# A change to a kernel

A Trainium2 kernel in raw Bass. Each change is traced through the code before it is run; then its result is given, and at the end why.

## The inputs

From the reference program:

~~~python
kernel_name = 'mk_decoder_preln_d1_seqx_r8_3a9c43'
~~~

The reference program's inputs, by name, type and shape:

~~~text
x: float32 [16, 128, 256]
ctx_2048: float32 [16, 128, 256]
L0_attn_Wq: float32 [256, 256]
L0_attn_Wk: float32 [256, 64]
L0_attn_Wv: float32 [256, 64]
L0_attn_Wo: float32 [256, 256]
L0_attn_head_scales: float32 [8]
L0_xattn_time_decay: float32 [256]
L0_xattn_time_first: float32 [256]
L0_ffn_w_gate: float32 [1024, 256]
L0_ffn_w_up: float32 [1024, 256]
L0_ffn_w_down: float32 [256, 1024]
~~~

## The kernel

This version passes the check below. Parts that the changes do not touch are left out, as marked.

~~~python
from contextlib import ExitStack
import numpy as np
import concourse.bass as bass
from concourse import mybir
F32 = mybir.dt.float32
F32R = mybir.dt.float32r
BF16 = mybir.dt.bfloat16
ALU = mybir.AluOpType
ACT = mybir.ActivationFunctionType
AX = mybir.AxisListType
P = 128
NB = 16
C = 256
KC = C // P
H, KVH, DH = 8, 2, 32
REP = H // KVH
# ... lines 17 to 27 left out
NP = NB // 2
TOK = 2 * P
T1 = P + 1
# ... lines 31 to 33 left out
def need(eng, sem, count):
    if count <= 0:
        return
    eng.wait_ge(sem, count)
def spread(ap, axis, n):
    ap = ap.unsqueeze(axis)
    shape = list(ap.shape)
    shape[axis] = n
    return ap.broadcast_to(shape)
def upto(count, n):
# ... lines 44 to 62 stand in the diff
        def sb(name, shape, dt=F32):
            return ctx.enter_context(nc.sbuf_tensor(name, shape, dt))
        def two(name, shape, dt=F32):
            return [sb(f"{name}{p}", shape, dt) for p in range(2)]
        def sem(name):
            return ctx.enter_context(nc.semaphore(name))
        bank = [ctx.enter_context(nc.psum_tensor(f"bank{i}", [P, 512], F32)) for i in range(2)]
# ... lines 70 to 104 left out
        decay = sb("decay", [P, KC * T1])
# ... lines 106 to 127 left out
        with ExitStack() as ph:
# ... lines 129 to 176 left out
            e_in = sa("b_e_in", [P, KC * T1])
            ev_in = sa("b_ev_in", [P, KC * T1])
            e_now = sa("b_e_now", [P, KC * P])
            ev_now = sa("b_ev_now", [P, KC * P])
            sum_e = sa("b_sum_e", [P, KC * T1])
            sum_ev = sa("b_sum_ev", [P, KC * T1])
            num = sa("b_num", [P, KC * P])
            dnm = sa("b_dnm", [P, KC * P])
            lnb = sa("b_ln", [P, KC * P])
            invb = sa("b_inv", [P, KC * P])
            y = sa("b_y", [P, KC * P])
            seg = lambda a, n: a[:, :].rearrange("c (s t) -> c s t", s=KC, t=n)
            lnd = sa("a_lnd", [P, REP * P])
            inv = sa("a_inv", [P, REP * P])
# ... lines 191 to 200 left out
            names = ("st6 mv ve rstd xn t1 xT proj rot qk v hi lo dq dir tq qT s mx rows mrow grow stk hl cmx ghl "
                     "rab gm gd sT nm es geo eg pd pn vn ln inv att wo x1").split()
            A = {n: sem(f"sa_{n}") for n in names}
            names = "carry st6 eps mv ve rstd xn kt e en ev evn se sev num dnm ln inv y yt x2".split()
# ... lines 205 to 216 left out
        yo = two("c_yo", [P, C])
# ... lines 218 to 239 left out
        hx = [wide[:, 0, 0:512]] + [bank[1]] * (NP - 1)
        turn_qs = [wide[:, 0, 512:1024]] + [bank[0]] * (NP - 1)
# ... lines 242 to 245 left out
        names = ("st6 eps mv mneg shift ve rstd xn t x3T hx am amc rcp qs rs fac qm qb dg ts qT srow g u z sl h bf hi lo had "
                 "am2 r2 rcp2 qs2 os qm2 t2 q2T dn yo").split()
        D = {n: sem(f"sc_{n}") for n in names}
        s_y = [sem(f"s_y{i}") for i in range(2)]
        with ExitStack() as ph:
# ... lines 251 to 257 left out
            def _(sp):
# ... lines 259 to 280 left out
                def load(u, p):
                    need(sp, B["ev"], u - 1)
                    need(sp, B["evn"], u - 1)
# ... lines 284 to 291 left out
                for u in range(NP):
                    for i in range(2):
                        sp.wait_ge(D["yo"], 2 * u + i + 1)
                        sp.dma_start(out[2 * u + i, :, :], yo[i][:, :]).then_inc(s_y[i], 16)
                for i in range(2):
                    sp.wait_ge(s_y[i], 16 * NP)
            @block.gpsimd
            def _(pool):
# ... lines 300 to 306 left out
                def normal(u, p):
                    need(pool, D["xn"], 2 * (u - 1))
                    need(pool, D["ve"], u + 1)
                    need(pool, D["mneg"], u + 1)
                    nc.gpsimd.tensor_tensor(c_rstd[p][:, :], c_ve[p][:, :], neg_half[:, 0:2], ALU.pow).then_inc(D["rstd"], 1)
                    need(pool, D["rstd"], u + 1)
                    nc.gpsimd.tensor_tensor(shift[p][:, :], mneg[p][:, :], c_rstd[p][:, :], ALU.mult).then_inc(D["shift"], 1)
                def scales(u, p):
                    need(pool, D["rs"], u + 1)
                    need(pool, D["ts"], u - 1)
                    nc.gpsimd.tensor_tensor(dg[p][:, :].rearrange("t (i s) -> t i s", i=2), spread(ident[:, :], 1, 2),
                                            spread(rs[p][:, :], 2, P), ALU.mult).then_inc(D["dg"], 1)
                def body(f, m, b, c, d):
                    if f is not None:
# ... lines 321 to 325 left out
                        nc.gpsimd.tensor_tensor(qk[p][:, :], rot_c[p][:, :], rot_s[p][:, :], ALU.add).then_inc(A["qk"], 1)
# ... lines 327 to 330 left out
                    if c is not None:
# ... lines 332 to 334 left out
                        need(pool, B["sev"], u - 1)
                        need(pool, B["e"], KC * (u + 1))
                        nc.gpsimd.tensor_tensor(seg(ev_in[p], T1)[:, :, 1:T1], seg(e_in[p], T1)[:, :, 1:T1], v,
                                                ALU.mult).then_inc(B["ev"], 1)
                        need(pool, B["num"], u - 1)
                        need(pool, B["en"], KC * (u + 1))
                        nc.gpsimd.tensor_tensor(seg(ev_now[p], P), seg(e_now[p], P), v, ALU.mult).then_inc(B["evn"], 1)
# ... lines 342 to 351 left out
                        nc.gpsimd.tensor_tensor(brstd[p][:, :], bve[p][:, :], neg_half[:, 0:1], ALU.pow).then_inc(B["rstd"], 1)
                def low(u, p, j):
                    if j == 0:
                        need(pool, D["had"], 2 * (u - 1))
                    need(pool, D["hi"], 4 * u + j + 1)
# ... lines 357 to 363 stand in the diff
                    if m is not None:
                        low(*m, 1)
                    if f is not None:
                        scales(*f)
                    if m is not None:
                        low(*m, 2)
                    if m is not None:
                        low(*m, 3)
                def attention(r):
                    if r == NB + 1:
                        scales(0, 0)
# ... lines 375 to 380 stand in the diff
                nc.scalar.preload_act_table_set("natural_log_exp_and_others")
                act.wait_ge(s_init, 19)
                def ternary(n):
                    act.wait_ge(s_wq, 3)
                    raw = w_raw_all[:, bass.ts(n, PIECE)]
                    nc.scalar.activation(raw, raw, ACT.Identity, scale=w_inv[:, bass.ds(n, 1)],
# ... lines 387 to 400 left out
                def scale2(u, p, i):
                    need(act, D["qs2"], 2 * u + i + 1)
                    need(act, D["t2"], 2 * (u - 1) + i + 1)
                    nc.scalar.activation(qm2[i][:, :], wide[:, 1 + i, :], ACT.Identity,
                                         scale=qs2[p][:, i:i + 1], bias=round_c[:, :]).then_inc(D["qm2"], 1)
# ... lines 406 to 409 left out
                def normed(u, p):
                    need(act, D["shift"], u + 1)
                    need(act, D["t"], u - 1)
                    if u < 2:
                        act.wait_ge(s_tern, PIECES - 2 + u)
                    for i in range(2):
                        nc.scalar.activation(c_xn[p][:, i, :], x_res[:, 2 * u + i, :], ACT.Identity,
                                             scale=c_rstd[p][:, i:i + 1], bias=shift[p][:, i:i + 1]).then_inc(D["xn"], 1)
                def turned(u, p):
                    need(act, D["t"], u + 1)
                    need(act, D["hx"], u - 1)
                    nc.scalar.copy(x3T[p][:, :], c_turn[:, :]).then_inc(D["x3T"], 1)
                def rounded(u, p):
                    need(act, D["qs"], u + 1)
                    need(act, D["qb"], u - 1)
                    for i in range(2):
                        nc.scalar.activation(qm[p][:, i * C:(i + 1) * C], hx[u][:, i * C:(i + 1) * C], ACT.Identity,
                                             scale=qs[p][:, i:i + 1], bias=round_c[:, :]).then_inc(D["qm"], 1)
# ... lines 428 to 436 left out
                def decays(u, p):
# ... lines 438 to 440 left out
                    need(act, B["se"], u - 1)
                    need(act, B["ev"], u - 1)
                    need(act, B["dnm"], u - 1)
                    need(act, B["evn"], u - 1)
                    for k in range(KC):
                        nc.scalar.activation(seg(e_in[p], T1)[:, k, 1:T1], kt[:, k * P:k * P + P], ACT.Exp,
                                             bias=guard_n[:, k:k + 1]).then_inc(B["e"], 1)
                    for k in range(KC):
                        nc.scalar.activation(seg(e_now[p], P)[:, k, 1:P], kt[:, k * P + 1:k * P + P], ACT.Exp,
                                             bias=first_g[:, k:k + 1]).then_inc(B["en"], 1)
                def geometric_weights(u, p):
# ... lines 452 to 457 stand in the diff
                        need(act, A["t1"], u + 1)
                        need(act, A["proj"], u - 1)
                        nc.scalar.copy(xT[p][:, :], turn[:, 0:C]).then_inc(A["xT"], 1)
                    if b is not None and b[0] < NB - 1:
                        geometric_weights(*b)
# ... lines 463 to 476 left out
                        nc.scalar.copy(v_now[p][:, :], v_in[p][:, :]).then_inc(A["vn"], 1)
                    if f is not None:
                        u, p = f
                        need(act, A["rot"], 3 * (u + 1))
                        if u == 4:
# ... lines 482 to 495 stand in the diff
                        need(act, A["tq"], u - 1)
                        nc.scalar.copy(split_q[p][:, :].rearrange("t (h s d) -> t h s d", h=H, s=2)[:, :, 0, :],
                                       qk[p][:, 0:H * DH].rearrange("t (h d) -> t h d", h=H)).then_inc(A["hi"], 1)
                        nc.scalar.copy(split_k[p][:, 0:512 // 2].rearrange("t (g r d) -> t g r d", g=KVH, r=4),
                                       spread(qk[p][:, H * DH:QKW].rearrange("t (g d) -> t g d", g=KVH), 2, 4)).then_inc(A["hi"], 1)
                    if b is not None:
                        u, p = b
                        need(act, A["pd"], u + 1)
                        need(act, A["inv"], u - 1)
                        nc.scalar.activation(lnd[p][:, :], pv_den[:, :], ACT.Ln).then_inc(A["ln"], 1)
# ... lines 506 to 511 stand in the diff
                        decays(*c)
                    if m is not None:
                        u, p = m
                        need(act, A["nm"], u + 1)
                        need(act, A["pn"], u - 1)
                        nc.scalar.activation(e_s[p][:, :], scoresT[:, :], ACT.Exp, scale=SCALE).then_inc(A["es"], 1)
                    if m is not None and m[0] == NB - 1:
                        geometric_weights(*m)
                    if f is not None:
# ... lines 521 to 528 left out
                        if u == 2:
                            act.wait_ge(s_dld, 2 * 16)
                            nc.scalar.activation(decay_w[:, :], decay_in[:, :], ACT.Exp).then_inc(s_dcy, 1)
                            act.wait_ge(s_dcy, 1)
                            nc.scalar.activation(decay_e[:, :], decay_w[:, :], ACT.Exp, scale=-1.0).then_inc(s_dcy, 1)
                        if 1 <= u <= 3:
                            n = u - 1
                            act.wait_ge(s_ffld[n], 16)
                            if n:
                                act.wait_ge(s_wabs, n)
                            nc.scalar.activation(w_junk, w_raw[n][:, :], ACT.Abs,
                                                 accum_out=w_abs[:, n:n + 1]).then_inc(s_wabs, 1)
# ... lines 541 to 553 stand in the diff
                    if m is not None:
                        high(*m, 1)
                    if m is not None:
                        silu(*m, 2)
                    if b is not None:
                        turned2(*b, 1)
                    if f is not None:
                        rounded(*f)
                    if h is not None:
                        scale2(*h, 0)
                    if m is not None:
                        high(*m, 2)
                    if m is not None:
                        silu(*m, 3)
                    if f is not None:
                        channels(*f)
                    if h is not None:
                        turned2(*h, 0)
# ... lines 572 to 579 stand in the diff
                    if r == NB - 1:
                        normed(0, 0)
                    if r == NB:
# ... lines 583 to 589 stand in the diff
                pe.wait_ge(s_idn, 16)
                def gate_up(u, p, j):
                    if j == 0:
                        need(pe, D["qT"], u + 1)
                        need(pe, D["srow"], u + 1)
# ... lines 595 to 604 left out
                def hadamard(u, p, i, half):
                    need(pe, D["hi"], 4 * u + 2 * half + 2)
                    need(pe, D["lo"], 4 * u + 2 * half + 2)
                    if half == 0:
                        need(pe, B["en"], KC * NB)
# ... lines 610 to 629 left out
                def turn_x(u, p):
                    need(pe, D["xn"], 2 * (u + 1))
                    need(pe, D["srow"], u)
                    need(pe, A["att"], NB - 2 if u == 0 else NB)
                    for k in range(KC):
                        for i in range(2):
                            at = (2 * k + i) * P
                            mm = nc.tensor.transpose(c_turn[:, at:at + P], c_xn[p][:, i, k * P:k * P + P], ident[:, :])
                    mm.then_inc(D["t"], 1)
                def transformed(u, p):
                    need(pe, D["x3T"], u + 1)
                    if u == 0:
                        pe.wait_ge(s_cst, 4)
                        need(pe, A["grow"], NB)
                    else:
                        need(pe, D["qm"], 2 * u)
                        need(pe, D["yo"], 2 * (u - 3))
                        need(pe, A["x1"], NB)
                        need(pe, B["x2"], NB - 2 + max(0, min(u - 2, 2)))
                    for i in range(2):
                        for k in range(KC):
                            mm = nc.tensor.matmul(hx[u][:, i * C:(i + 1) * C], x3T[p][:, (2 * k + i) * P:(2 * k + i + 1) * P],
                                                  had256[:, k, :], start=(k == 0), stop=(k == KC - 1))
                    mm.then_inc(D["hx"], 1)
                def turned_back(u, p):
                    need(pe, D["qb"], u + 1)
                    need(pe, D["yo"], 2 * (u - 3) + 1)
                    for k in range(KC):
                        for i in range(2):
                            at = (2 * k + i) * P
                            nc.tensor.transpose(turn_q[u][:, at:at + P], qb[p][:, i * C + k * P:i * C + k * P + P], ident_b[:, :])
                    need(pe, D["dg"], u + 1)
                    nc.tensor.matmul(turn_s[u], ones[:, :], dg[p][:, :], start=True, stop=True).then_inc(D["ts"], 1)
                def idle_work(dst, n):
                    for _ in range(n):
                        nc.tensor.matmul(dst[:, 0:P], ones[:, :], ones[:, :], start=True, stop=True)
                def context_out(u, p):
                    need(pe, B["y"], u + 1)
                    if u >= NB - 2:
                        need(pe, D["yo"], 2 * (u - NB + 1))
                        need(pe, D["qm"], 2 * (u - NB + 5))
                    need(pe, A["ln"], upto(u + 3, NB))
                    need(pe, A["x1"], upto(u + 2, NB))
                    need(pe, B["x2"], u)
                    for k in range(KC):
                        mm = nc.tensor.transpose(yt[:, k * P:k * P + P], y[p][:, k * P:k * P + P], ident[:, :])
                    mm.then_inc(B["yt"], 1)
                def keys(u, p):
                    need(pe, B["xn"], u + 1)
                    need(pe, A["eg"], upto(u + 2, NB))
                    need(pe, B["en"], KC * u)
# ... lines 681 to 683 left out
                def geometric(u, p):
                    need(pe, A["eg"], u)
                    need(pe, B["en"], KC * (u - 1))
# ... lines 687 to 696 left out
                def body(f, m, b, c, d):
                    if m is not None and m[0] == NB - 1:
                        turn_x(0, 0)
# ... lines 700 to 802 left out
                    if f is not None:
# ... lines 804 to 808 left out
                        need(pe, A["mx"], u)
                        need(pe, A["stk"], u)
                        for j, sp in enumerate([split_q[p]] * 4 + [split_k[p]] * 4):
                            mm = nc.tensor.transpose(scores[:, j * P:j * P + P].bitcast(F32R),
                                                     sp[:, (j % 4) * P:(j % 4) * P + P], ident_r[:, :])
# ... lines 814 to 819 stand in the diff
                            pe.wait_ge(s_wox, REP)
                        need(pe, A["att"], u + 1)
                        need(pe, A["ln"], u + 1)
                        for i in range(REP):
# ... lines 824 to 848 stand in the diff
                        if f is None:
                            need(pe, D["srow"], NP)
                            need(pe, D["yo"], 2 * b[0] - 1)
                        project_down(*b, 0)
                    if h is not None:
                        hadamard(*h, 1, 0)
                    if m is not None:
                        gate_up(*m, 3)
                    if f is not None:
                        turned_back(*f)
                    if h is not None:
                        turn2(*h, 0)
                        hadamard(*h, 1, 1)
                    if b is not None:
                        need(pe, D["qm"], 2 * (done if f is None else done + 1))
                        need(pe, D["yo"], 2 * b[0])
                        project_down(*b, 1)
                def attention(r):
                    body(*slots(r, NB, 5))
                    if r == NB:
                        transformed(0, 0)
                def pair(r):
                    if r in (3, 4):
                        context_out(NB - 5 + r, (r + 1) % 2)
                    feed(*slots(r, NP, 4))
                woven(attention, pair)
            @block.vector
            def _(dve):
# ... lines 877 to 888 left out
                for p in range(2):
                    nc.vector.memset(seg(e_in[p], T1)[:, :, 0:1], 0.0).then_inc(s_b0, 1)
                    nc.vector.memset(seg(ev_in[p], T1)[:, :, 0:1], 0.0).then_inc(s_b0, 1)
                    nc.vector.memset(seg(e_now[p], P)[:, :, 0:1], 1.0).then_inc(s_b0, 1)
                def statistics(g):
# ... lines 894 to 900 left out
                    nc.vector.tensor_scalar(ve[:, 4 * g:4 * g + 4], mv[:, 4 * g:4 * g + 4, 1], LN_EPS, None,
                                            ALU.add).then_inc(A["ve"], 1)
# ... lines 903 to 905 left out
                def gated(u, p, j):
                    two_ = lambda a: a.rearrange("c (m t) -> c m t", m=2)
                    if j == 0:
                        need(dve, D["srow"], u + 1)
                    need(dve, D["g"], 4 * u + j + 1)
                    if u == 0:
                        dve.wait_ge(s_cst, 4)
                        dve.wait_ge(s_wox, REP)
                    need(dve, D["sl"], 4 * u + j - 1)
                    nc.vector.scalar_tensor_tensor(out=two_(z[j % 2][:, :]), in0=two_(gate), scalar=w_scale[:, 0:1],
                                                   in1=spread(s_row[p][:, :], 1, 2), op0=ALU.mult, op1=ALU.mult).then_inc(D["z"], 1)
                def hidden(u, p, j):
                    n = 4 * u + j
                    need(dve, D["sl"], n + 1)
                    need(dve, D["u"], n + 1)
                    need(dve, D["bf"], 2 * (n - 1))
                    nc.vector.tensor_tensor(hh[j % 2][:, :], up, sl[j % 2][:, :], ALU.mult).then_inc(D["h"], 1)
                    need(dve, D["h"], n + 1)
                    need(dve, D["hi"], n - 1)
                    need(dve, D["lo"], n - 1)
                    lo, hi = hh[j % 2][:, 0:TOK], hh[j % 2][:, TOK:2 * TOK]
                    nc.vector.tensor_tensor(hb[j % 2][:, 0:TOK], lo, hi, ALU.add).then_inc(D["bf"], 1)
                    nc.vector.tensor_tensor(hb[j % 2][:, TOK:2 * TOK], lo, hi, ALU.subtract).then_inc(D["bf"], 1)
# ... lines 929 to 934 left out
                def factors(u, p, i):
# ... lines 936 to 940 left out
                    nc.vector.tensor_scalar(r2[p][:, c], am2[p][:, c], fac[:, bass.ds(n, 1)], Q_EPS,
                                            ALU.mult, ALU.max).then_inc(D["r2"], 1)
# ... lines 943 to 945 left out
                    need(dve, D["yo"], n - 3 + 2 * i)
                    nc.vector.tensor_scalar(os_[p][:, c], r2[p][:, c], w_scale[:, 2:3], 1.0 / 127.0,
                                            ALU.mult, ALU.mult).then_inc(D["os"], 1)
                    need(dve, D["rcp2"], n + 1)
                    need(dve, D["qm2"], n - 3 + 2 * i)
                    nc.vector.scalar_tensor_tensor(out=qs2[p][:, c], in0=rcp2[p][:, c], scalar=127.0, in1=fac[:, bass.ds(n, 1)],
                                                   op0=ALU.mult, op1=ALU.mult).then_inc(D["qs2"], 1)
                def residual(u, p, i):
# ... lines 954 to 956 left out
                    nc.vector.scalar_tensor_tensor(out=yo[i][:, :], in0=down[i], scalar=os_[p][:, i:i + 1],
                                                   in1=x_res[:, 2 * u + i, :], op0=ALU.mult, op1=ALU.add).then_inc(D["yo"], 1)
                def pair_stats(u, p):
                    need(dve, B["x2"], 2 * u + 2)
                    need(dve, D["mv"], 2 * (u - 1))
                    for i in range(2):
                        nc.vector.bn_stats(c_st6[p][:, i, :], x_res[:, 2 * u + i, :]).then_inc(D["st6"], 1)
                    need(dve, D["rstd"], u - 1)
                    need(dve, D["xn"], 2 * (u - 1))
                    need(dve, D["st6"], 2 * (u + 1))
                    nc.vector.memset(c_ve[p][:, :], LN_EPS).then_inc(D["eps"], 1)
                    for i in range(2):
                        nc.vector.bn_aggr(c_mv[p][:, i, :], c_st6[p][:, i, :]).then_inc(D["mv"], 1)
                    need(dve, D["eps"], u + 1)
                    need(dve, D["mv"], 2 * (u + 1))
                    nc.vector.tensor_scalar(mneg[p][:, :], c_mv[p][:, :, 0], -1.0, None, ALU.mult).then_inc(D["mneg"], 1)
                    nc.vector.tensor_tensor(c_ve[p][:, :], c_mv[p][:, :, 1], c_ve[p][:, :], ALU.add).then_inc(D["ve"], 1)
                def pair_scale(u, p):
                    need(dve, D["hx"], u + 1)
                    need(dve, D["amc"], u - 1)
                    nc.vector.tensor_reduce(am[p][:, :], hx[u].rearrange("t (i c) -> t i c", i=2), AX.X, ALU.max,
                                            apply_absolute_value=True).then_inc(D["am"], 1)
                    need(dve, D["am"], u + 1)
                    need(dve, D["rs"], u - 1)
                    nc.vector.tensor_scalar(amc[p][:, :], am[p][:, :], Q_EPS, None, ALU.max).then_inc(D["amc"], 1)
                    need(dve, D["amc"], u + 1)
                    nc.vector.reciprocal(rcp[p][:, :], amc[p][:, :]).then_inc(D["rcp"], 1)
                    need(dve, D["rcp"], u + 1)
                    need(dve, D["qm"], 2 * (u - 1))
                    nc.vector.tensor_scalar(qs[p][:, :], rcp[p][:, :], 127.0, None, ALU.mult).then_inc(D["qs"], 1)
                    need(dve, D["dg"], u - 1)
                    need(dve, D["fac"], u - 1)
                    nc.vector.tensor_scalar(rs[p][:, :], amc[p][:, :], 1.0 / 127.0, None, ALU.mult).then_inc(D["rs"], 1)
                    need(dve, D["rs"], u + 1)
                    nc.vector.tensor_scalar(fac[:, bass.ts(u, 2)], rs[p][:, :], w_scale[:, 1:2], None, ALU.mult).then_inc(D["fac"], 1)
                def context_now(u, p):
                    need(dve, B["num"], u + 1)
                    need(dve, B["inv"], u + 1)
                    need(dve, B["yt"], u)
                    nc.vector.tensor_tensor(y[p][:, :], num[p][:, :], invb[p][:, :], ALU.mult).then_inc(B["y"], 1)
                def context_add(u, p):
# ... lines 998 to 1014 stand in the diff
                        need(dve, B["kt"], u - 1)
                        nc.vector.tensor_scalar(bxn[p][:, :], x_res[:, u, :], bmv[p][:, 0:1], brstd[p][:, :],
                                                ALU.subtract, ALU.mult).then_inc(B["xn"], 1)
                    if m is not None:
                        u, p = m
                        need(dve, A["s"], u + 1)
                        need(dve, A["rows"], u - 1)
# ... lines 1022 to 1038 stand in the diff
                        need(dve, A["qk"], u - 1)
                        nc.vector.tensor_tensor(rot_c[p][:, :], pj[:, 0:QKW], cos_t[:, :], ALU.mult).then_inc(A["rot"], 1)
                        half = lambda a: a.rearrange("t (h s d) -> t h s d", h=NQK, s=2)
                        for s in range(2):
                            nc.vector.tensor_tensor(half(rot_s[p][:, :])[:, :, s, :], half(pj[:, 0:QKW])[:, :, 1 - s, :],
                                                    half(sin_t[:, :])[:, :, s, :], ALU.mult).then_inc(A["rot"], 1)
                        if u == 4:
                            nc.vector.tensor_scalar(w_scale[:, :], bank[1][:, PW:PW + 3], 1.0 / (P * NW), Q_EPS,
                                                    ALU.mult, ALU.max).then_inc(s_wq, 1)
# ... lines 1048 to 1056 left out
                    if m is not None:
                        u, p = m
                        need(dve, A["cmx"], u + 1)
                        nc.vector.tensor_tensor(ra[p][:, :], g_row[p][0:8, :], cmax[p][0:8, :], ALU.mult).then_inc(A["rab"], 1)
                        nc.vector.tensor_tensor(rb[p][:, :], g_row[p][32:40, :], cmax[p][32:40, :], ALU.mult).then_inc(A["rab"], 1)
# ... lines 1062 to 1082 left out
                    if m is not None:
# ... lines 1084 to 1087 left out
                        nc.vector.tensor_tensor(*diagonal(p), ALU.mult).then_inc(A["gd"], 1)
                    if b is not None:
                        u, p = b
                        need(dve, A["pn"], u + 1)
                        need(dve, A["inv"], u + 1)
                        need(dve, A["wo"], u)
# ... lines 1094 to 1099 stand in the diff
                        need(dve, A["dir"], u - 1)
                        qv = qk[p][:, :].rearrange("t (h d) -> t h d", h=NQK)
                        signed = dirs[:, :].rearrange("t (s h d) -> t s h d", s=2, h=H)
                        dv = dq[p][:, :].rearrange("t (a s h d) -> t a s h d", a=2, s=2, h=H)
                        nc.vector.tensor_tensor(dv[:, 0], spread(qv[:, 0:H, 0:3], 1, 2), signed, ALU.mult).then_inc(A["dq"], 1)
                        for g in range(KVH):
                            r = slice(g * REP, (g + 1) * REP)
                            nc.vector.tensor_tensor(dv[:, 1, :, r, :], spread(spread(qv[:, H + g, 0:3], 1, REP), 1, 2),
                                                    signed[:, :, r, :], ALU.mult).then_inc(A["dq"], 1)
# ... lines 1109 to 1111 left out
                        nc.vector.tensor_reduce(proj_v[p], dv, AX.X, ALU.add).then_inc(A["dir"], 1)
                    if e is not None and e[0] == 2:
                        dve.wait_ge(s_wold, 4 * KVH * 16)
                        nc.vector.tensor_scalar(head_mix[0:64, :], hs_in[0:64, :], -1.0, 1.0, ALU.mult, ALU.add).then_inc(s_mix, 1)
                        nc.vector.tensor_copy(head_mix[64:P, :], hs_in[64:P, :]).then_inc(s_mix, 1)
                        dve.wait_ge(s_mix, 2)
                        for i, h in enumerate((0, 2, 1, 3)):
                            nc.vector.tensor_scalar(w_o[:, i, :], w_o_raw[:, h, :], head_mix[:, h:h + 1], None,
                                                    ALU.mult).then_inc(s_wox, 1)
# ... lines 1121 to 1129 left out
                    if e is not None:
# ... lines 1131 to 1134 left out
                        nc.vector.tensor_scalar(xn[p][:, :], x_res[:, u, :], mv[:, u, 0:1], rstd[:, bass.ds(u, 1)],
                                                ALU.subtract, ALU.mult).then_inc(A["xn"], 1)
# ... lines 1137 to 1147 left out
                    if b is not None:
# ... lines 1149 to 1151 left out
                        nc.vector.tensor_tensor(x_res[:, u, :], x_res[:, u, :], wo_o, ALU.add).then_inc(A["x1"], 1)
                    if e is not None and e[0] == 3:
                        dve.wait_ge(s_dld, 2 * 16)
                        nc.vector.tensor_scalar(guard[:, :], first_in[:, :], 0.0, None, ALU.max).then_inc(s_grd, 1)
                        nc.vector.memset(decay[:, :], 0.0).then_inc(s_grd, 1)
                        dve.wait_ge(s_grd, 2)
                        nc.vector.tensor_scalar(guard_n[:, :], guard[:, :], -1.0, None, ALU.mult).then_inc(s_grd, 1)
                        nc.vector.tensor_tensor(first_g[:, :], first_in[:, :], guard[:, :], ALU.subtract).then_inc(s_grd, 1)
                        dve.wait_ge(s_dcy, 2)
                        for k in range(KC):
                            nc.vector.tensor_scalar(decay[:, k * T1 + 1:(k + 1) * T1],
                                                    ones[:, :],
                                                    decay_e[:, k:k + 1], None, ALU.mult).then_inc(s_grd, 1)
                    if b is not None:
# ... lines 1166 to 1172 left out
                        need(dve, B["xn"], u - 1)
                        need(dve, B["st6"], u + 1)
                        nc.vector.memset(bve[p][:, :], LN_EPS).then_inc(B["eps"], 1)
                        nc.vector.bn_aggr(bmv[p][:, :], bst6[p][:, :]).then_inc(B["mv"], 1)
                        need(dve, B["eps"], u + 1)
# ... lines 1178 to 1183 stand in the diff
                        pair_stats(*f)
                    if m is not None:
                        hidden(*m, 0)
                    if f is not None and f[0] in (3, 4):
                        context_add(NB - 5 + f[0], (f[0] + 1) % 2)
                    if m is not None:
                        gated(*m, 1)
                    if b is not None:
                        factors(*b, 1)
                    if m is not None:
                        hidden(*m, 1)
                    if h is not None:
                        largest(*h, 0)
                    if m is not None:
                        gated(*m, 2)
                    if f is not None:
                        pair_scale(*f)
                    if h is not None:
                        factors(*h, 0)
                    if m is not None:
                        hidden(*m, 2)
                    if b is not None:
                        residual(*b, 0)
                    if m is not None:
                        gated(*m, 3)
                        hidden(*m, 3)
                    if h is not None:
                        largest(*h, 1)
                    if b is not None:
                        residual(*b, 1)
                def attention(r):
                    if r == NB - 3:
                        pair_stats(0, 0)
# ... lines 1217 to 1224 stand in the diff
    f = (pos * inv[None, :]).astype(np.float32)
    cos, sin = np.cos(f).astype(np.float32), np.sin(f).astype(np.float32)
    tri = np.arange(P)
    signs = np.array([[a, b, c] for a in (1.0, -1.0) for b in (1.0, -1.0) for c in (1.0, -1.0)], np.float32)
    dirs = (signs / np.sqrt(3.0)).astype(np.float32)
# ... lines 1230 to 1277 left out
~~~

## The check

Each version is built for the chip and then run in the instruction-level simulator with its race detector on. The run must end, and the outputs must be finite and agree with the reference within bounds. A version can fail by a data race, a semaphore race, a deadlock, NaN or inf, wrong values, a read of memory that it has not written, or a refusal by the build. The simulator fills memory that was never written with NaN and refuses most reads of bytes that still belong to an earlier tile.

## Change 1, to the kernel above

~~~diff
--- before.py
+++ after.py
@@ -44,19 +44,14 @@
     return min(count, n)
 def slots(r, n, stages):
     return [(r - s, (r - s) % 2) if 0 <= r - s < n else None for s in range(stages)]
-def woven(attention, pair, late=None):
-    for r in range(NB + 2):
+def woven(attention, pair, finish=None):
+    for r in range(NB + 3):
         attention(r)
     pair(1)
-    attention(NB + 2)
     pair(2)
-    if late:
-        late(NB - 2)
-    attention(NB + 3)
-    pair(3)
-    if late:
-        late(NB - 1)
-    for r in range(4, NP + 3):
+    if finish:
+        finish()
+    for r in range(3, NP + 3):
         pair(r)
 def decoder_layer(nc, t, out):
     with ExitStack() as ctx:
@@ -357,7 +352,7 @@
                     nc.gpsimd.tensor_tensor(h_lo[p][:, j::FQ, :], hb[j % 2][:, :].rearrange("c (m t) -> c m t", m=2),
                                             h_hi[p][:, j::FQ, :].bitcast(F32), ALU.subtract).then_inc(D["lo"], 1)
                 def feed(f, m, h, b):
-                    if f is not None:
+                    if f is not None and f[0] > 1:
                         normal(*f)
                     if m is not None:
                         low(*m, 0)
@@ -375,6 +370,8 @@
                     if r == NB - 1:
                         normal(0, 0)
                     body(*slots(r, NB, 5))
+                    if r == NB + 1:
+                        normal(1, 1)
                 woven(attention, lambda r: feed(*slots(r, NP, 4)))
             @block.scalar
             def _(act):
@@ -452,6 +449,13 @@
                     need(act, A["geo"], u + 1)
                     need(act, A["pn"], u - 1)
                     nc.scalar.activation(e_g[p][:, :], geo[:, :], ACT.Exp).then_inc(A["eg"], 1)
+                def context_inverse(u, p):
+                    need(act, B["dnm"], u + 1)
+                    need(act, B["inv"], u - 1)
+                    nc.scalar.activation(lnb[p][:, :], dnm[p][:, :], ACT.Ln).then_inc(B["ln"], 1)
+                    need(act, B["ln"], u + 1)
+                    need(act, B["y"], u - 1)
+                    nc.scalar.activation(invb[p][:, :], lnb[p][:, :], ACT.Exp, scale=-1.0).then_inc(B["inv"], 1)
                 def body(f, m, b, c, d):
                     if f is not None:
                         u, p = f
@@ -482,14 +486,8 @@
                             act.wait_ge(s_wq, 1)
                         need(act, A["vn"], u - 1)
                         nc.scalar.copy(v_in[p][:, :], pj[:, QKW:PW]).then_inc(A["v"], 1)
-                    if d is not None:
-                        u, p = d
-                        need(act, B["dnm"], u + 1)
-                        need(act, B["inv"], u - 1)
-                        nc.scalar.activation(lnb[p][:, :], dnm[p][:, :], ACT.Ln).then_inc(B["ln"], 1)
-                        need(act, B["ln"], u + 1)
-                        need(act, B["y"], u - 1)
-                        nc.scalar.activation(invb[p][:, :], lnb[p][:, :], ACT.Exp, scale=-1.0).then_inc(B["inv"], 1)
+                    if d is not None and m is not None:
+                        context_inverse(*d)
                     if f is not None:
                         u, p = f
                         need(act, A["qk"], u + 1)
@@ -506,6 +504,8 @@
                         need(act, A["ln"], u + 1)
                         need(act, A["att"], u - 1)
                         nc.scalar.activation(inv[p][:, :], lnd[p][:, :], ACT.Exp, scale=-1.0).then_inc(A["inv"], 1)
+                    if d is not None and m is None and d[0] < NB - 2:
+                        context_inverse(*d)
                     if c is not None and m is not None:
                         decays(*c)
                     if c is not None and m is None:
@@ -541,13 +541,13 @@
                 def feed(f, m, h, b):
                     if m is not None:
                         silu(*m, 0)
-                    if f is not None:
+                    if f is not None and f[0] > 1:
                         normed(*f)
                     if m is not None:
                         silu(*m, 1)
                     if m is not None:
                         high(*m, 0)
-                    if f is not None:
+                    if f is not None and f[0] > 1:
                         turned(*f)
                     if b is not None:
                         scale2(*b, 1)
@@ -572,8 +572,6 @@
                     if m is not None:
                         high(*m, 3)
                 def attention(r):
-                    if r >= NB + 2:
-                        nc.scalar.preload_act_table_set("natural_log_exp_and_others")
                     if r == NB:
                         turned(0, 0)
                     body(*slots(r, NB, 5))
@@ -583,7 +581,14 @@
                         rounded(0, 0)
                     if r == NB + 1:
                         channels(0, 0)
-                woven(attention, lambda r: feed(*slots(r, NP, 4)))
+                        normed(1, 1)
+                    if r == NB + 2:
+                        turned(1, 1)
+                def finish():
+                    nc.scalar.preload_act_table_set("natural_log_exp_and_others")
+                    for u in (NB - 2, NB - 1):
+                        context_inverse(u, u % 2)
+                woven(attention, lambda r: feed(*slots(r, NP, 4)), finish)
             @block.tensor
             def _(pe):
                 pe.wait_ge(s_init, 19)
@@ -814,6 +819,8 @@
                         mm.then_inc(A["tq"], 1)
                     if m is not None and m[0] == NB - 1:
                         geometric(*m)
+                    if b is not None and b[0] == NB - 1:
+                        turned_back(0, 0)
                     if b is not None:
                         u, p = b
                         if u == 0:
@@ -824,25 +831,27 @@
                             mm = nc.tensor.matmul(wo_o, att[p][:, i * P:i * P + P], w_o[:, i, :],
                                                   start=(i == 0), stop=(i == REP - 1))
                         mm.then_inc(A["wo"], 1)
-                    if b is not None and b[0] == NB - 1:
-                        turned_back(0, 0)
                     if d is not None and d[0] < NB - 2:
                         context_out(*d)
+                    if b is not None and b[0] == NB - 1:
+                        turn_x(1, 1)
                 def feed(f, m, h, b):
                     done = NP if f is None else f[0]
                     if m is not None:
                         gate_up(*m, 0)
+                    if f is not None and f[0] == 1:
+                        transformed(*f)
                     if h is not None:
                         hadamard(*h, 0, 0)
                     if m is not None:
                         gate_up(*m, 1)
                     if h is not None:
                         hadamard(*h, 0, 1)
-                    if f is not None:
+                    if f is not None and f[0] > 1:
                         turn_x(*f)
                     if m is not None:
                         gate_up(*m, 2)
-                    if f is not None:
+                    if f is not None and f[0] > 1:
                         transformed(*f)
                     if b is not None:
                         turn2(*b, 1)
@@ -998,17 +1007,30 @@
                     need(dve, B["yt"], u + 1)
                     need(dve, A["wo"], upto(u + 3, NB))
                     nc.vector.tensor_tensor(x_res[:, u, :], x_res[:, u, :], yt, ALU.add).then_inc(B["x2"], 1)
+                def scans(u, p):
+                    need(dve, B["e"], KC * (u + 1))
+                    need(dve, B["dnm"], u)
+                    nc.vector.tensor_tensor_scan(sum_e[p][:, :], decay[:, :], e_in[p][:, :], 0.0,
+                                                 ALU.mult, ALU.add).then_inc(B["se"], 1)
+                    need(dve, B["ev"], u + 1)
+                    need(dve, B["num"], u)
+                    nc.vector.tensor_tensor_scan(sum_ev[p][:, :], decay[:, :], ev_in[p][:, :], 0.0,
+                                                 ALU.mult, ALU.add).then_inc(B["sev"], 1)
+                def denominator(u, p):
+                    need(dve, B["se"], u + 1)
+                    need(dve, B["en"], KC * (u + 1))
+                    need(dve, B["ln"], u)
+                    nc.vector.tensor_tensor(seg(dnm[p], P), seg(sum_e[p], T1)[:, :, 0:P], seg(e_now[p], P),
+                                            ALU.add).then_inc(B["dnm"], 1)
+                def numerator(u, p):
+                    need(dve, B["sev"], u + 1)
+                    need(dve, B["evn"], u + 1)
+                    need(dve, B["y"], u)
+                    nc.vector.tensor_tensor(seg(num[p], P), seg(sum_ev[p], T1)[:, :, 0:P], seg(ev_now[p], P),
+                                            ALU.add).then_inc(B["num"], 1)
                 def body(e, f, m, b, c, d):
                     if d is not None:
-                        u, p = d
-                        need(dve, B["e"], KC * (u + 1))
-                        need(dve, B["dnm"], u)
-                        nc.vector.tensor_tensor_scan(sum_e[p][:, :], decay[:, :], e_in[p][:, :], 0.0,
-                                                     ALU.mult, ALU.add).then_inc(B["se"], 1)
-                        need(dve, B["ev"], u + 1)
-                        need(dve, B["num"], u)
-                        nc.vector.tensor_tensor_scan(sum_ev[p][:, :], decay[:, :], ev_in[p][:, :], 0.0,
-                                                     ALU.mult, ALU.add).then_inc(B["sev"], 1)
+                        scans(*d)
                     if c is not None:
                         u, p = c
                         need(dve, B["rstd"], u + 1)
@@ -1022,17 +1044,8 @@
                         nc.vector.tensor_reduce(mx[p][:, :], scores[:, :].rearrange("t (h s) -> t h s", h=H),
                                                 AX.X, ALU.max).then_inc(A["mx"], 1)
                     if d is not None:
-                        u, p = d
-                        need(dve, B["se"], u + 1)
-                        need(dve, B["en"], KC * (u + 1))
-                        need(dve, B["ln"], u)
-                        nc.vector.tensor_tensor(seg(dnm[p], P), seg(sum_e[p], T1)[:, :, 0:P], seg(e_now[p], P),
-                                                ALU.add).then_inc(B["dnm"], 1)
-                        need(dve, B["sev"], u + 1)
-                        need(dve, B["evn"], u + 1)
-                        need(dve, B["y"], u)
-                        nc.vector.tensor_tensor(seg(num[p], P), seg(sum_ev[p], T1)[:, :, 0:P], seg(ev_now[p], P),
-                                                ALU.add).then_inc(B["num"], 1)
+                        denominator(*d)
+                        numerator(*d)
                     if f is not None:
                         u, p = f
                         need(dve, A["proj"], u + 1)
@@ -1094,6 +1107,8 @@
                         nc.vector.tensor_tensor(att[p][:, :], pv_num[:, :], inv[p][:, :], ALU.mult).then_inc(A["att"], 1)
                     if d is not None and d[0] < NB - 2:
                         context_now(*d)
+                    if b is not None and b[0] == NB - 1:
+                        pair_stats(1, 1)
                     if f is not None:
                         u, p = f
                         need(dve, A["qk"], u + 1)
@@ -1178,6 +1193,17 @@
                         need(dve, B["mv"], u + 1)
                         nc.vector.tensor_tensor(bve[p][:, :], bmv[p][:, 1:2], bve[p][:, :], ALU.add).then_inc(B["ve"], 1)
                 def feed(f, m, h, b):
+                    if f is not None and f[0] == 1:
+                        gated(*m, 0)
+                        gated(*m, 1)
+                        hidden(*m, 0)
+                        gated(*m, 2)
+                        hidden(*m, 1)
+                        pair_scale(*f)
+                        gated(*m, 3)
+                        hidden(*m, 2)
+                        hidden(*m, 3)
+                        return
                     if m is not None:
                         gated(*m, 0)
                     if f is not None:
@@ -1217,8 +1243,17 @@
                     body(*slots(r + 1, NB, 6))
                     if r == NB:
                         pair_scale(0, 0)
+                def pair(r):
+                    if r == 2:
+                        scans(NB - 1, (NB - 1) % 2)
+                    feed(*slots(r, NP, 4))
+                def finish():
+                    denominator(NB - 1, (NB - 1) % 2)
+                    context_now(NB - 2, NB % 2)
+                    numerator(NB - 1, (NB - 1) % 2)
+                    context_now(NB - 1, (NB - 1) % 2)
                 attention(-1)
-                woven(attention, lambda r: feed(*slots(r, NP, 4)), lambda u: context_now(u, u % 2))
+                woven(attention, pair, finish)
 def constants():
     pos = np.arange(P, dtype=np.float32)[:, None]
     inv = (1.0 / np.float32(10000.0) ** (np.arange(0, DH, 2, dtype=np.float32) / np.float32(DH))).astype(np.float32)
~~~

### Trace

1. The diff, hunk by hunk.
 - `woven`: attention 0..18, pair 1, pair 2, `finish`, pair 3..10. Previously attention(18), attention(19), late(14) and late(15) were interleaved with pairs 1 to 3.
 - Pool: `normal(1,1)` goes after body(17); `feed` normalises only for f>1.
 - ACT: `context_inverse` becomes a function (B dnm, ln, inv; lnb, invb). It runs in the body for units up to 13, and for 14 and 15 in `finish`. `normed(1,1)` goes to r=17 and `turned(1,1)` to r=18. The table preload moves to `finish`.
 - PE: `turned_back(0,0)` moves before wo(15), `turn_x(1,1)` goes to the end of body(17), and `transformed(1)` follows `gate_up(0,0)`.
 - DVE: `scans`, `denominator` and `numerator` become functions. `pair_stats(1,1)` goes to r=17. Pair 1 gets its own order. `scans(15)` runs in pair(2) and the rest in `finish`.

2. Is every unit of `context_inverse` done exactly once? At r=16, d=12 and m=15, so the early site runs. At r=17, d=13 and m is None, so the later site runs because 13<14. At r=18, d=14 fails both tests. `finish` runs 14 and 15. Units 0..12 use the early site. The B ln and inv counts end at 16.

3. Are the DVE units complete? `slots(r+1,16,6)` at r=18 gives c=15, d=14, so scans, denominator and numerator of 14 run. `denominator(14)` needs ln 14, from ACT r=17. `numerator(14)` needs y 14, from `context_now(13)` at r=17. Unit 15 gets `scans` in pair(2) and the rest in `finish`. The old attention(19) printed no other work for d=15: `context_out` and `context_now` are limited to d<14. Any work of d in left-out lines is not visible.

4. `scans(15)` needs e 32, dnm 15, ev 16 and num 15. ACT `decays` and Pool's c block for unit 15 belong to attention(18), and denominator and numerator 14 are earlier on DVE. Pool's ev(15) needs sev 14. None of these needs a later DVE instruction.

5. Can `finish` lock? ACT `context_inverse(14)` needs dnm 15 (r=18), inv 14 and y 14, all present, and gives ln 15 and inv 15. DVE `denominator(15)` waits for se 16, en 32 and ln 15, then gives dnm 16. `context_now(14, 0)` needs num 15, inv 15 and yt 14; `context_out(13)` on PE at r=17 gave yt 14. `numerator(15)` needs y 15, just produced, plus sev 16 and evn 16. `context_inverse(15)` needs dnm 16, ln 16 and y 14.
 `context_now(15,1)` needs yt 15, which PE supplies only in pair(3) through `context_out(14, 0)`. That call precedes PE's `feed` and needs y 15, qm 2*(14-16+5)=6, A ln 16, A x1 16 and x2 14. qm 6 is `rounded(2)`, in ACT pair(2), ahead of ACT's `finish`. PE therefore does not need DVE pair(3) first. The wait resolves.

6. Buffer reuse there: y[1] is rewritten after yt 15, while its old reader was yt 14. dnm[1] is rewritten after ln 15, while its old reader was ln 14. invb[1] waits for y 14, its old reader. All are covered by completion semaphores.

7. The early chain for unit 1 at r=17. DVE `pair_stats(1,1)` sits after att(15) and `context_now(13)`, and needs x2 4. It gives ve 2 and mneg 2. Pool `normal(1,1)` needs those, gives rstd 2 and shift 2. ACT `normed(1,1)` needs shift 2 and s_tern PIECES-1, giving xn 4. Previously it came in pair(1) directly after attention(17), with only `silu(0,0)` in front, so no printed ACT attention work moved across it. PE `turn_x(1,1)` needs xn 4, srow 1 and att 16. srow 1 comes with `channels(0,0)`, just before `normed`.
 Does Pool's body(17) wait for something behind `turn_x`? Its B rstd(15) depends on x1(15), hence on wo(15), which PE issues before `turn_x`. The chain is acyclic.

8. c_turn reuse: `turn_x(1)` overwrites what `turned(0,0)` read. `transformed(0)` waited x3T 1, and srow 1 descends from it, so the read has completed. `turned(1,1)` at r=18 waits t 2. Between them PE runs attention(18), here `keys(15)`, and can run `gate_up(0,0)`, which stands before `transformed(1)`. Its waits, on eg and en, and `geometric`'s wait on en, suggest kt shares space with geo, as does the hadamard wait on `KC * NB`. The bank of c_turn is left out.

9. `turned_back(0,0)` moved in front of wo(15), losing the cover of att 16 and ln 16. Could it overwrite pv_num or pv_den? `turn_qs[0]` is `wide[:, 0, 512:1024]`, beside `hx[0]` in `wide[:, 0, 0:512]`, which `transformed(0)` writes at r=16 with only A grow 16. The 1024-column scores fit such a row. The pv operands are 512 columns each, and with scores and scoresT in two rows they would fill another row. A pv row at index 0 would already conflict with `hx[0]`. Its own qb 1 puts it behind `rounded(0,0)`, and dg 1 comes from Pool at the start of r=17. The exact assignment is left out; the printed lines show no conflict. If qb is made as late as `channels`, wo(15) is only delayed, since no printed ACT line before it needs wo(15).

10. DVE pair(1) order: f=1, m=0, h and b None, so the early return drops nothing else. `gated(1)` now precedes `hidden(0)`. It needs g 2 and sl 0. Would PE's `gate_up(0,1)` wait for h 1 before its gate half? g and u are separate counts and gate is read only by z; with the gate half guarded by z and the up half by h it proceeds. Lines 595-604 are left out, so this remains a possible lock but is not shown.

11. The rest of pair 1: `hidden(0)` needs sl 1 and u 1. `gated(2)` needs g 3 and sl 1. `hidden(1)` needs sl 2, u 2. ACT `silu(0)`, `silu(1)`, `high(0)`, `high(1)` follow z and bf in that order. `pair_scale(1)` needs hx 2; `transformed(1)` waits x3T 2, qm 2, x1 16, x2 14, all from attention, and stands before `gate_up(0,1)`. `gated(3)` needs sl 2. `hidden(2)` needs sl 3, from `silu(2)` after `high(1)`, whose bf comes from `hidden(1)`. `rounded(1)` has qs 2 before `hidden(2)` is reached. `silu(3)` follows `high(2)`, then `hidden(3)`. `turned_back(1)` follows `gate_up(0,3)`, which may need h 3, available. No cycle.

12. Space shared over time: `yo` and others are allocated after the first `ph` closes, so c_ buffers may lie on b_ bytes. dnm[0] now lives across pair(1) and pair(2), and lnb[0] and invb[0] are written after pair(2). Earlier, num[0] and dnm[0] were written after pair(1), and lnb[1] and dnm[1] after pair(2). The placement is left out, so a clash cannot be shown.

13. Tables: attention 0..18 is contiguous under the first preload; `finish` preloads again before Ln and Exp. The Trainium skill's page "ScalarE: Activation LUTs" says a natural_log_exp set holds both and that the compiler places a load for each activation needing one.

14. Weighing: no certain fault follows from the printed lines. The riskiest new access is `turned_back(0,0)` writing `wide[:, 0, 512:1024]` without the wo waits, closed by the `hx[0]` write beside it and `need(pe, D["qb"], u + 1)`. Next is the gate half under `gated(1)` before `hidden(0)`. The forecast is a pass, with deadlock or a race as the residue.

Verdict before the run: it passes the check (chance of passing: 77 in 100).

### Result

The version failed with a data race.

~~~text
PsumBankConflict: PSUM bank conflict (core 0): DVE READ(bank1) and the earlier PE WRITE(bank1) both use PSUM bank 1, partitions 0-31, and nothing orders them: the earlier instruction is PE instruction #1437 and engine DVE is only synchronized with PE instructions through #1435.
Prior Instruction I-3995 :  PE Matmult out=[dt.float32@bank1_set+384:[[512, 128], [1, 128]]] in=[dt.float32@ident_set:[[128, 128], [1, 128]], dt.float32@b_y1_set+128:[[256, 128], [1, 128]]] start_tensor_calc=True stop_tensor_calc=True is_transpose=True tile_size=(128, 128) tile_position=(0, 0)  update:S[sb_yt]++1
Current Instruction I-6582 : DVE TensorScalarPtr wait:S[sc_dn]>=2 out=[dt.float32@c_yo1_set:[[256, 128], [1, 256]]] in=[dt.float32@bank1_set:[[512, 128], [1, 256]], dt.float32@c_os0_set+1:[[2, 128], [1, 1]], dt.float32@x_res_set+256:[[4096, 128], [1, 256]]] op0=AluOpType.mult reverse0=False op1=AluOpType.add reverse1=False apply_transpose=False is_tensor_scalar_addr=False is_scalar_tensor_tensor=True is_tensor_tensor_scan=False negate_second_output=False  update:S[sc_yo]++1
~~~

## Trying a fix

The DVE read waits for `sc_dn` >= 2, takes `bank1` columns 0 to 255 and writes `c_yo1` with `x_res_set+256`: `residual(0, 0, 1)`, last in DVE's pair(3). PE #1437 reads `b_y1_set+128` and writes `bank1_set+384`: the last transpose of `context_out(15, 1)`, at the start of PE's pair(4). DVE knows PE only through #1435. In `context_out` unit 15 waits for `D["yo"]` at 2 * (15 - 16 + 1) = 0, so not at all, and qm 8 comes from `rounded(3)`, before that read. Earlier `late(15)` gave y 16 after DVE's pair(3), which covered it. The change's `context_now(NB - 1, (NB - 1) % 2)` in `finish` gives y 16 before pair(3). PE has to wait for yo 2. Unit 14 runs in pair(3), before `project_down(0, 0, 1)`, and needs yo 0. Correcting this count keeps `finish` whole.

~~~diff
--- before.py
+++ after.py
@@ -672,5 +672,5 @@
                     need(pe, B["y"], u + 1)
                     if u >= NB - 2:
-                        need(pe, D["yo"], 2 * (u - NB + 1))
+                        need(pe, D["yo"], 2 * (u - NB + 2))
                         need(pe, D["qm"], 2 * (u - NB + 5))
                     need(pe, A["ln"], upto(u + 3, NB))
~~~

With yo 2, `context_out(15, 1)` starts after DVE's last instruction of pair(3), the cover that y 16 used to give. That residual needs only dn 2, which PE issued in pair(3), so no cycle appears. Unit 14 still waits for nothing. The residue is storage: y[1] of unit 15 now has to live through pair(3), and dnm, lnb and invb are used later, while left-out allocations may share their bytes. A second race there is possible, a pass more likely. Chance of passing: 80 in 100.

The patched version passed the check.

The run confirms that a yo wait of 2 orders `context_out(15, 1)` after DVE's read, with no deadlock and no storage clash found; the patched version was not run on a chip. This cures the fault. It gives up the overlap of those transposes, and of PE's work queued behind them, with unit 0's second residual. "That residual needs only dn 2" is too strong: dn 2 is the one wait that the message shows, the lines before the instruction (954 to 956) are left out, and it also reads `os_` and `x_res`, both written earlier on DVE's own queue, which adds no cycle. "Unit 14 still waits for nothing" holds for yo alone.

## Why change 1 failed

The Trainium skill's PSUM page decides it: TensorE and VectorE on one bank and quadrant at once collide even at disjoint columns, raising `PSUM_COLLISION` and mostly corrupting the reader. Before the change, `need(pe, B["y"], u + 1)` protected the read through DVE's queue order. A chip would be harmed whenever the two accesses overlap; this was not run there.

The trace in hindsight. Step 5 followed y 15 and `context_now(15,1)` only as a deadlock question. It listed the waits of `context_out(14, 0)` without the yo term, and never evaluated `context_out(15, 1)`, where that term is 0. Step 6 then treated reuse of y, dnm and invb and called all covered, without asking what the later y 16 had protected in the output bank.

The bank assignments of `down` and `yt` are not in the printed code and were known only from the message, but their sharing was likely: `transformed`, which writes bank1 for u>0, waits on both yo and x2, and at u=4 demands yo 2. `context_out(15, 1)` in the same pair(4) demanded none.

Step 5 also misstated two counts: `context_inverse(14)` needs inv 13 and y 13, by `u - 1`, not 14. Step 10's possible lock under `gated(1)` did not occur: the patched version keeps that order and passes. Step 14 ranked the earlier `turned_back(0,0)` as the riskiest access, but the patched version keeps that placement too; the lost wait in `context_out(15, 1)` belonged at the head of that list.

To carry over. When a producer moves ahead of other work on its own queue, list every consumer waiting on its semaphore and check whether that wait also covered the work jumped over. Evaluate the remaining waits with numbers, one equal to 0 included, for each PSUM bank that the consumer touches and each buffer that it reads or writes.
